# Reordered start-up (weight split, reciprocal, constants wait), one more pipeline step of late finishing on the vector engine, and the final store shared by two DMA queues

A Trainium2 kernel in raw Bass, reviewed for correctness before it was run.

## The reference

~~~python
import numpy as np
import jax
import jax.numpy as jnp
def _softmax(x, axis=-1):
    return jax.nn.softmax(x, axis=axis)
def _gelu(x):
    return jax.nn.gelu(x, approximate=True)
def _silu(x):
    return jax.nn.silu(x)
def _sigmoid(x):
    return jax.nn.sigmoid(x)
def _layernorm(x, axis=-1, eps=1e-5):
    m = jnp.mean(x, axis=axis, keepdims=True)
    v = jnp.var(x, axis=axis, keepdims=True)
    return (x - m) / jnp.sqrt(v + eps)
def _scatter_add(tgt, idx, src, axis=0):
    return tgt.at[idx].add(src)
def _segment_sum(src, seg, n):
    return jax.ops.segment_sum(src, seg, n)
kernel_name = 'mk_adj_preln_d1_adj_256_0c8b20'
def setup_inputs(seed: int = 0):
    np.random.seed(seed)
    _w = jnp.asarray
    def _rec_inputs():
        import jax
        import jax.numpy as jnp
        _gk = jax.random.key(seed)
        x = -0.0002928 + 1 * jax.random.normal(jax.random.fold_in(_gk, 1), (8192, 256), jnp.float32)
        _a = jax.random.bernoulli(jax.random.fold_in(_gk, 2), 0.00195312, (8192, 8192))
        adj = _a.astype(jnp.int32)
        return x, adj
    x, adj = _rec_inputs()
    def _L0_gnn_setup():
        import jax, jax.numpy as jnp
        import numpy as np
        N = 16384
        F_IN = 256
        F_OUT = 256
        key = jax.random.key(seed)
        k1, k2, k3 = jax.random.split(key, 3)
        x = jax.random.normal(k1, (N, F_IN), dtype=jnp.float32)
        adj = jax.random.randint(k2, (N, N), 0, 2, dtype=jnp.int32)
        stdv = np.sqrt(6.0 / (2 * F_IN + F_OUT)).astype(np.float32)
        weight = jax.random.uniform(k3, (2 * F_IN, F_OUT), dtype=jnp.float32, minval=-stdv, maxval=stdv)
        bias = jnp.zeros((F_OUT,), dtype=jnp.float32)
        return {'x': x, 'adj': adj, 'weight': weight, 'bias': bias}
    _L0_gnn_all = _L0_gnn_setup()
    _L0_gnn_in = {k: v for k, v in _L0_gnn_all.items() if k in ('weight', 'bias', )}
    del _L0_gnn_all
    return {
        "x": x,
        "adj": adj,
        "L0_gnn_weight": _L0_gnn_in["weight"],
        "L0_gnn_bias": _L0_gnn_in["bias"],
    }
def reference(x, adj, L0_gnn_weight, L0_gnn_bias):
    import jax
    import jax.numpy as jnp
    def _L0_gnn_ref(x, adj, weight, bias):
        import jax, jax.numpy as jnp
        import numpy as np
        N = 16384
        F_IN = 256
        F_OUT = 256
        a = adj.astype(x.dtype)
        deg = jnp.sum(a, axis=1, keepdims=True)
        x1 = a @ x / deg
        n_x = jnp.concatenate([x1, x], axis=1)
        return n_x @ weight + bias
    h = jnp.maximum(_layernorm(x, axis=-1), 0.0)
    x = x + _L0_gnn_ref(h, adj, L0_gnn_weight, L0_gnn_bias)
    return x
_drawn_inputs = setup_inputs
def setup_inputs(seed=0):
    import zlib
    import numpy as np
    out = dict(_drawn_inputs(seed))
    spreads = {'L0_gnn_bias': (0.0, 0.1)}
    factors = {}
    for name, (base, spread) in spreads.items():
        noise = np.random.default_rng([zlib.crc32(name.encode()), seed]).standard_normal(out[name].shape)
        drawn = base * np.exp(spread * noise) if base else spread * noise
        out[name] = jnp.asarray(drawn.astype(out[name].dtype))
    for name, factor in factors.items():
        out[name] = (out[name] * factor).astype(out[name].dtype)
    return out
~~~

## The kernel before

This version passed the check below.

~~~python
import concourse.bass as bass
from concourse import mybir
from contextlib import ExitStack
def graph_layer_kernel(nc: bass.Bass, x: bass.AP, adj: bass.AP, weight: bass.AP, bias: bass.AP, out: bass.AP):
    fp32, fp16, bf16 = mybir.dt.float32, mybir.dt.float16, mybir.dt.bfloat16
    i32, u32 = mybir.dt.int32, mybir.dt.uint32
    ALU = mybir.AluOpType
    ACT = mybir.ActivationFunctionType
    P = 128
    N, F = x.shape
    FO = weight.shape[1]
    Q = 4
    K = P // Q
    NT = N // P
    PAIRS = NT // 2
    C = N // Q
    FC = F // P
    SCALE = 2.0 ** 11
    EPS = 1e-5
    XB = 4
    NB = NT // XB
    STATS, NORM, RELU, HIGH, LOW, TRANS, EVAC, AGG = 7, 5, 4, 3, 2, 1, -1, -12
    STEPS = range(-STATS, PAIRS - EVAC)
    CAST_AT = {0: 0, 3: 1, 6: 2, 9: 3, 22: 4, 25: 5, 29: 6, 31: 7}
    DEG_AT = 12
    ORDER = [('x', b) for b in range(1, 6)] + [('adj', 0), ('x', 6), ('x', 7), ('adj', 1)] + \
            [('x', b) for b in range(8, NB)]
    assert Q == 4 and F == 256 and FO == 256 and F * SCALE ** 2 < 65504 ** 2 and NB == 16
    adj_v = adj.rearrange("(g t k e) (q c) -> t e q k g c", g=Q, k=K, e=2, q=Q)
    xt_v = out.rearrange("(g t k e) f -> t g k e f", g=Q, k=K, e=2)
    out_v = out.rearrange("(g t k e) f -> t g k e f", g=Q, k=K, e=2)
    xb_v = x.rearrange("(g b t k e) f -> b g k t (e f)", g=Q, b=NB, k=K, e=2)
    z_v = out.rearrange("(g b t k e) f -> b g k t (e f)", g=Q, b=NB, k=K, e=2)
    ctx = ExitStack()
    with ctx:
        def sb(name, shape, dt):
            return ctx.enter_context(nc.sbuf_tensor(name, shape, dt))
        def ps(name, shape, dt):
            return ctx.enter_context(nc.psum_tensor(name, shape, dt))
        def sem(name):
            return ctx.enter_context(nc.semaphore(name))
        gparts = sb("gparts", [P, NT, 2 * F], fp16)
        stage = sb("stage", [P, 2, 2, 2, C], i32)
        cast = sb("cast", [P, 2, C], fp16)
        adjT = sb("adjT", [P, 2, PAIRS, Q, K], u32)
        xlast = sb("xlast", [P, 4 * XB * F], fp32)
        work = sb("work", [P, 8 * F], fp32)
        regions = [adjT[:, 1].rearrange("p t g k -> p (t g k)").bitcast(fp32)] + \
                  [stage[:, 1, h].rearrange("p g c -> p (g c)").bitcast(fp32) for h in range(2)] + [xlast[:, :]]
        xb = [r.rearrange("p (n t f) -> p n t f", n=4, t=XB)[:, i] for r in regions for i in range(4)]
        wsb = xlast[:, 3 * XB * F:].rearrange("p (c s f) -> p c s f", c=FC, s=2)
        hf = work[:, :].rearrange("p (n t f) -> p n t f", n=4, t=2)
        xt = work[:, 0:2 * F].rearrange("p (n f) -> p n f", n=2)
        res = work[:, 2 * F:4 * F].rearrange("p (n f) -> p n f", n=2)
        low = work[:, 4 * F:5 * F]
        aggf = work[:, 5 * F:6 * F]
        zb = work[:, 6 * F:8 * F].rearrange("p (n f) -> p n f", n=2)
        hT = sb("hT", [P, 2, 2, FC, 2, P], fp16)
        wparts = sb("wparts", [P, 2, FC, 2 * FO], fp16)
        biasb = sb("biasb", [P, 2, FO], fp32)
        wmax = sb("wmax", [P, 1], fp32)
        wtop = sb("wtop", [P, 1], fp32)
        wpow = sb("wpow", [P, 1], fp32)
        wrec = sb("wrec", [P, 1], fp32)
        wscale = sb("wscale", [P, 1], fp32)
        unscale = sb("unscale", [P, 1], fp32)
        ident = sb("ident", [P, P], fp16)
        fold = sb("fold", [P, P], bf16)
        gmask = sb("gmask", [P, 3, Q], fp32)
        rowsum = sb("rowsum", [P, 2, Q], fp32)
        rest = sb("rest", [P, 2, Q], fp32)
        sumparts = sb("sumparts", [P, 2, 3, Q], bf16)
        zero = sb("zero", [P, Q], fp32)
        degq = sb("degq", [P, 3 * Q], fp32)
        deg = sb("deg", [P, 1], fp32)
        rdeg = sb("rdeg", [P, 2], fp32)
        stats = sb("stats", [P, 2, XB, 6], fp32)
        mv = sb("mv", [P, NB, XB, 2], fp32)
        var = sb("var", [P, NB, XB], fp32)
        mneg = sb("mneg", [P, NB, XB], fp32)
        std = sb("std", [P, NB, XB], fp32)
        r0 = sb("r0", [P, NB, XB], fp32)
        r1 = sb("r1", [P, NB, XB], fp32)
        rs = sb("rs", [P, NB, XB], fp32)
        nb = sb("nb", [P, NB, XB], fp32)
        p_agg0 = ps("p_agg0", [P, 2 * F], fp32)
        p_deg = ps("p_deg", [P, 512], fp32)
        p_t = [ps(f"p_t{i}", [P, 2, FC, 2, P], fp16) for i in range(2)]
        p_gz = [ps(f"p_gz{i}", [P, 2, 2 * FO], fp32) for i in range(2)]
        p_agg = [p_agg0, p_gz[0][:, 0]]
        adj16 = adjT[:, :, :, :, :].bitcast(fp16).rearrange("p s t g (k e) -> p s t (g k) e", e=2)
        cast32 = cast[:, :, :].bitcast(u32)
        x_in = [sem(f"x_in{b}") for b in range(NB)]
        w_in = sem("w_in")
        bias_in = sem("bias_in")
        staged = [[sem(f"staged{e}{h}") for h in range(2)] for e in range(2)]
        consts = sem("consts")
        cstep = sem("cstep")
        stats_v = sem("stats_v")
        std_ready = sem("std_ready")
        recip_ready = sem("recip_ready")
        wmax_ready = sem("wmax_ready")
        wtop_ready = sem("wtop_ready")
        wscale_ready = sem("wscale_ready")
        w_scaled = sem("w_scaled")
        w_high = sem("w_high")
        w_ready = sem("w_ready")
        norm_ready = sem("norm_ready")
        relu_done = sem("relu_done")
        high_done = sem("high_done")
        h_ready = sem("h_ready")
        hT_done = sem("hT_done")
        hT_ready = sem("hT_ready")
        gz_done = sem("gz_done")
        g_high = sem("g_high")
        z_done = sem("z_done")
        g_ready = sem("g_ready")
        z_sent = [sem(f"z_sent{r}") for r in range(4)]
        cast_done = sem("cast_done")
        group_done = sem("group_done")
        sums_split = sem("sums_split")
        deg_done = sem("deg_done")
        deg_read = sem("deg_read")
        deg_sum = sem("deg_sum")
        rdeg_ready = sem("rdeg_ready")
        agg_done = sem("agg_done")
        low_ready = sem("low_ready")
        agg_sum = sem("agg_sum")
        fin_done = sem("fin_done")
        xt_in = sem("xt_in")
        xt_ready = sem("xt_ready")
        sent = sem("sent")
        last_sent = sem("last_sent")
        split_step = sem("split_step")
        wstep = sem("wstep")
        vstep = sem("vstep")
        def after(eng, s, v):
            if not isinstance(v, int) or v > 0:
                eng.wait_ge(s, v)
        def load_adj(eng, t, e, h, quadrants):
            for q in quadrants:
                eng.dma_start(stage[K * q:K * q + K, e, h, :, :],
                              adj_v[t, e, q, :, 2 * h:2 * h + 2, :]).then_inc(staged[e][h], 16)
        block = ctx.enter_context(nc.Block())
        @block.sync
        def _(sp):
            def load_x(b):
                if b == NB - 1:
                    sp.wait_ge(w_ready, 1)
                for g in (0, 2, 1, 3):
                    sp.dma_start(xb[b][K * g:K * g + K].rearrange("p (t e) f -> p t (e f)", e=2),
                                 xb_v[b, g]).then_inc(x_in[b], 16)
            def store_z(b):
                sp.wait_ge(z_done, 2 * b + 2)
                for g in (0, 2, 1, 3):
                    sp.dma_start(z_v[b, g], xb[b][K * g:K * g + K].rearrange("p (t e) f -> p t (e f)", e=2))\
                      .then_inc(z_sent[b // 4], 16)
            def load_tile(t, e, quadrants=(0, 1)):
                for h in range(2):
                    sp.wait_ge(cast_done, t * 8 + (4 * e + 2 * h + 2 - 8))
                    load_adj(sp, t, e, h, quadrants)
            def load_xt(t):
                after(sp, xt_ready, t)
                for g in range(Q):
                    sp.dma_start(xt[K * g:K * g + K], xt_v[t, g]).then_inc(xt_in, 16)
            load_x(0)
            for s in range(2):
                sp.dma_start(wsb[:, :, s, :], weight.rearrange("(s c p) f -> s p c f", s=2, p=P)[s]).then_inc(w_in, 16)
            for kind, i in ORDER:
                if kind == "x":
                    load_x(i)
                else:
                    load_adj(sp, 0, 0, i, (0, 2, 1, 3))
            for e in range(2):
                sp.dma_start(biasb[:, e], bias.rearrange("(a f) -> a f", a=1).broadcast_to([P, FO]))\
                  .then_inc(bias_in, 16)
            for b in range(NB):
                store_z(b)
                if b in (8, 12):
                    h = (b - 8) // 4
                    sp.wait_ge(z_sent[h + 1], 4 * 16 * Q)
                    load_adj(sp, 0, 1, h, (0, 2, 1, 3))
                if b == 5:
                    load_tile(1, 0, (0, 2, 1, 3))
            for r in range(4):
                sp.wait_ge(z_sent[r], 4 * 16 * Q)
            load_xt(0)
            load_tile(1, 1, (0, 2, 1, 3))
            with sp.Fori(2, PAIRS) as t:
                load_tile(t, 0)
                load_xt(t - 1)
                load_tile(t, 1)
            load_xt(PAIRS - 1)
            for e in range(2):
                sp.wait_ge(fin_done, NT - 1 + e)
                for g in range(Q):
                    sp.dma_start(out_v[PAIRS - 1, g, :, e, :], res[K * g:K * g + K, e, :]).then_inc(last_sent, 16)
            sp.wait_ge(last_sent, 2 * 16 * Q)
        @block.gpsimd
        def _(pool):
            made = [0]
            def step(ins):
                made[0] += 1
                ins.then_inc(cstep, 1)
                pool.wait_ge(cstep, made[0])
            step(pool.memset(ident[:, :], 0.0))
            step(pool.memset(fold[:, :], 0.0))
            step(pool.memset(gmask[:, :, :], 0.0))
            step(pool.memset(zero[:, :], 0.0))
            for m, d in [(ident, 0)] + [(fold, d) for d in range(1 - Q, Q)]:
                step(pool.affine_select(out=m[:, :], in_=m[:, :], compare_op=ALU.not_equal, fill=1.0,
                                        base=-K * d, pattern=[[-1, P]], channel_multiplier=1))
            for g in range(Q):
                last = pool.memset(gmask[K * g:K * g + K, :, g], 1.0)
            last.then_inc(consts, 1)
            def norm_scale(b):
                pool.wait_ge(recip_ready, b + 1)
                step(pool.tensor_tensor(r1[:, b], r0[:, b], r0[:, b], ALU.mult))
                step(pool.tensor_tensor(r1[:, b], r1[:, b], var[:, b], ALU.mult))
                step(pool.tensor_scalar(r1[:, b], r1[:, b], -0.5 * SCALE, 1.5 * SCALE, ALU.mult, ALU.add))
                step(pool.tensor_tensor(rs[:, b], r1[:, b], r0[:, b], ALU.mult))
                pool.tensor_tensor(nb[:, b], mneg[:, b], rs[:, b], ALU.mult).then_inc(norm_ready, 1)
            def low_part(q):
                pool.wait_ge(high_done, q + 1)
                gp = gparts[:, 2 * q:2 * q + 2]
                pool.tensor_tensor(gp[:, :, F:2 * F], hf[:, q % 4], gp[:, :, 0:F], ALU.subtract).then_inc(h_ready, 1)
            def split_sums(t, e):
                pool.wait_ge(cast_done, t * 8 + (4 * e + 4))
                after(pool, deg_done, t * 2 + (e - 1))
                n = t * 8 + 4 * e
                rows, left, parts = rowsum[:, e], rest[:, e], sumparts[:, e]
                pool.tensor_tensor(parts[:, 0], rows, zero[:, :], ALU.add).then_inc(split_step, 1)
                pool.wait_ge(split_step, n + 1)
                pool.tensor_tensor(left, rows, parts[:, 0], ALU.subtract).then_inc(split_step, 1)
                pool.wait_ge(split_step, n + 2)
                pool.tensor_tensor(parts[:, 1], left, zero[:, :], ALU.add).then_inc(split_step, 1)
                pool.wait_ge(split_step, n + 3)
                pool.tensor_tensor(left, left, parts[:, 1], ALU.subtract).then_inc(split_step, 1)
                pool.wait_ge(split_step, n + 4)
                pool.tensor_tensor(parts[:, 2], left, zero[:, :], ALU.add).then_inc(sums_split, 1)
            for p in STEPS:
                if p == 1 - STATS:
                    pool.wait_ge(wmax_ready, 1)
                    pool.partition_all_reduce(wtop[:, :], wmax[:, :], P, bass.bass_isa.ReduceOp.max)\
                        .then_inc(wtop_ready, 1)
                if 0 <= p + LOW < PAIRS:
                    low_part(p + LOW)
                if (p + NORM) % 2 == 0 and 0 <= p + NORM < PAIRS:
                    norm_scale((p + NORM) // 2)
                if p == DEG_AT:
                    split_sums(0, 0)
            def add_bias(t):
                pool.wait_ge(xt_in, t * (16 * Q) + 16 * Q)
                after(pool, fin_done, t * 2)
                pool.tensor_tensor(zb[:, :, :], xt[:, :, :], biasb[:, :, :], ALU.add).then_inc(xt_ready, 1)
            def send(t):
                pool.wait_ge(fin_done, t * 2 + 2)
                for g in range(Q):
                    pool.dma_start(out_v[t, g], res[K * g:K * g + K]).then_inc(sent, 16)
            split_sums(0, 1)
            pool.wait_ge(bias_in, 32)
            add_bias(0)
            split_sums(1, 0)
            split_sums(1, 1)
            send(0)
            with pool.Fori(2, PAIRS) as t:
                add_bias(t - 1)
                split_sums(t, 0)
                split_sums(t, 1)
                send(t - 1)
            add_bias(PAIRS - 1)
            pool.wait_ge(sent, 16 * Q * (PAIRS - 1))
        @block.scalar
        def _(act):
            def sqrt_var(b):
                act.wait_ge(stats_v, b + 1)
                nc.scalar.activation(std[:, b], var[:, b], ACT.Sqrt).then_inc(std_ready, 1)
            def relu(q):
                b = q // 2
                act.wait_ge(norm_ready, b + 1)
                after(act, h_ready, q - 3)
                for e in range(2):
                    i = 2 * (q % 2) + e
                    last = nc.scalar.activation(hf[:, q % 4, e], xb[b][:, i], ACT.Relu,
                                                bias=nb[:, b, i:i + 1], scale=rs[:, b, i:i + 1])
                last.then_inc(relu_done, 1)
            def copy_hT(q):
                act.wait_ge(hT_done, q + 1)
                after(act, gz_done, q - 1)
                nc.scalar.activation(hT[:, q % 2], p_t[q % 2][:, :, :, :, :], ACT.Copy).then_inc(hT_ready, 1)
            def high_g(q):
                act.wait_ge(z_done, q + 1)
                nc.scalar.activation(gparts[:, 2 * q:2 * q + 2, 0:F], p_gz[q % 2][:, :, 0:F], ACT.Copy,
                                     scale=1.0 / (SCALE * F)).then_inc(g_high, 1)
            def cast_group(t, e, g):
                if g % 2 == 0:
                    act.wait_ge(staged[e][g // 2], t * (16 * Q) + 16 * Q)
                after(act, group_done, t * 8 + (4 * e + g - 1))
                if g == 0:
                    after(act, sums_split, t * 2 + (e - 1))
                nc.scalar.activation(cast[:, g % 2], stage[:, e, g // 2, g % 2], ACT.Copy,
                                     accum_out=rowsum[:, e, g:g + 1]).then_inc(cast_done, 1)
            def scale_low(t, e):
                act.wait_ge(agg_done, t * 2 + (e + 1))
                act.wait_ge(rdeg_ready, t * 2 + (e + 1))
                after(act, agg_sum, t * 2 + e)
                nc.scalar.activation(low, p_agg[e][:, F:2 * F], ACT.Copy,
                                     scale=rdeg[:, e:e + 1]).then_inc(low_ready, 1)
            def load_half(t, e, h):
                act.wait_ge(cast_done, t * 8 + (4 * e + 2 * h + 2 - 8))
                load_adj(act, t, e, h, (2, 3))
            def tile(t, e, loading=True):
                cast_group(t, e, 0)
                cast_group(t, e, 1)
                scale_low(t - 1, e)
                if loading:
                    load_half(t + 1, e, 0)
                cast_group(t, e, 2)
                cast_group(t, e, 3)
                if loading:
                    load_half(t + 1, e, 1)
            for p in STEPS:
                if (p + NORM) % 2 == 0 and 0 <= p + NORM < PAIRS:
                    sqrt_var((p + NORM) // 2)
                if p == -NORM + 1:
                    act.wait_ge(wscale_ready, 1)
                    nc.scalar.activation(wsb, wsb, ACT.Copy, scale=wscale[:, 0:1]).then_inc(w_scaled, 1)
                if 0 <= p + TRANS < PAIRS:
                    copy_hT(p + TRANS)
                if 0 <= p + EVAC < PAIRS:
                    high_g(p + EVAC)
                if 0 <= p + RELU < PAIRS:
                    relu(p + RELU)
                if p in CAST_AT:
                    cast_group(0, CAST_AT[p] // Q, CAST_AT[p] % Q)
            tile(1, 0)
            tile(1, 1)
            with act.Fori(2, PAIRS - 1) as t:
                tile(t, 0)
                tile(t, 1)
            tile(PAIRS - 1, 0, loading=False)
            tile(PAIRS - 1, 1, loading=False)
            for e in range(2):
                scale_low(PAIRS - 1, e)
        @block.vector
        def _(dve):
            steps = [0]
            def step(ins):
                steps[0] += 1
                ins.then_inc(vstep, 1)
                dve.wait_ge(vstep, steps[0])
            def norm_stats(q):
                b = q // 2
                if q % 2 == 0:
                    dve.wait_ge(x_in[b], 16 * Q)
                for i in range(2 * (q % 2), 2 * (q % 2) + 2):
                    last = nc.vector.bn_stats(stats[:, b % 2, i], xb[b][:, i])
                step(last)
                if q % 2 == 1:
                    for i in range(XB):
                        last = nc.vector.bn_aggr(mv[:, b, i], stats[:, b % 2, i])
                    step(last)
                    nc.vector.tensor_scalar(var[:, b], mv[:, b, :, 1], EPS, None, ALU.add).then_inc(stats_v, 1)
                    step(nc.vector.tensor_scalar(mneg[:, b], mv[:, b, :, 0], -1.0, None, ALU.mult))
            def recip_std(b):
                dve.wait_ge(std_ready, b + 1)
                nc.vector.reciprocal(r0[:, b], std[:, b]).then_inc(recip_ready, 1)
            def high_part(q):
                dve.wait_ge(relu_done, q + 1)
                nc.vector.tensor_copy(gparts[:, 2 * q:2 * q + 2, 0:F], hf[:, q % 4]).then_inc(high_done, 1)
            def make_z(q):
                dve.wait_ge(gz_done, q + 1)
                z = xb[q // 2][:, 2 * (q % 2):2 * (q % 2) + 2]
                nc.vector.scalar_tensor_tensor(out=z, in0=p_gz[q % 2][:, :, FO:2 * FO], scalar=unscale[:, 0:1],
                                               in1=z, op0=ALU.mult, op1=ALU.add).then_inc(z_done, 1)
            def low_g(q):
                dve.wait_ge(g_high, q + 1)
                gp = gparts[:, 2 * q:2 * q + 2]
                nc.vector.scalar_tensor_tensor(out=gp[:, :, F:2 * F], in0=p_gz[q % 2][:, :, 0:F],
                                               scalar=1.0 / (SCALE * F), in1=gp[:, :, 0:F],
                                               op0=ALU.mult, op1=ALU.subtract).then_inc(g_ready, 1)
            def transpose_group(t, e, g):
                dve.wait_ge(cast_done, t * 8 + (4 * e + g + 1))
                if g == 0:
                    after(dve, agg_done, t * 2 + (e - 1))
                nc.vector.transpose(adjT[:, e, :, g, :], cast32[:, g % 2].rearrange("p (t k) -> p t k", k=K))\
                  .then_inc(group_done, 1)
            def degree(t, e):
                dve.wait_ge(deg_done, t * 2 + (e + 1))
                nc.vector.tensor_tensor(degq[:, :], p_deg[:, 0:3 * Q], gmask[:, :, :].rearrange("p a g -> p (a g)"),
                                        ALU.mult).then_inc(deg_read, 1)
                dve.wait_ge(deg_read, t * 2 + (e + 1))
                nc.vector.reduce_sum(deg[:, :], degq[:, :], axis=mybir.AxisListType.X).then_inc(deg_sum, 1)
                dve.wait_ge(deg_sum, t * 2 + (e + 1))
                nc.vector.reciprocal(rdeg[:, e:e + 1], deg[:, :]).then_inc(rdeg_ready, 1)
            def finish(t, e):
                n = t * 2 + (e + 1)
                dve.wait_ge(low_ready, n)
                nc.vector.scalar_tensor_tensor(out=aggf, in0=p_agg[e][:, 0:F], scalar=rdeg[:, e:e + 1],
                                               in1=low, op0=ALU.mult, op1=ALU.add).then_inc(agg_sum, 1)
                dve.wait_ge(agg_sum, n)
                if e == 0:
                    dve.wait_ge(xt_ready, t + 1)
                    after(dve, sent, t * (16 * Q))
                nc.vector.tensor_tensor(res[:, e], aggf, zb[:, e], ALU.add).then_inc(fin_done, 1)
            def largest_weight():
                dve.wait_ge(w_in, 32)
                nc.vector.tensor_reduce(wmax[:, :], wsb.rearrange("p c s f -> p (c s) f"), mybir.AxisListType.XY,
                                        ALU.max, apply_absolute_value=True).then_inc(wmax_ready, 1)
            def scale_factors():
                dve.wait_ge(wtop_ready, 1)
                step(nc.vector.tensor_scalar(wtop[:, :], wtop[:, :], 2.0 ** -100, None, ALU.max))
                step(nc.vector.tensor_scalar(wpow[:, :].bitcast(i32), wtop[:, :].bitcast(i32), 0x7F800000, None,
                                             ALU.bitwise_and))
                step(nc.vector.reciprocal(wrec[:, :], wpow[:, :]))
                step(nc.vector.tensor_scalar(wscale[:, :], wrec[:, :], 2.0 ** 14, None, ALU.mult))
                nc.vector.tensor_scalar(unscale[:, :], wpow[:, :], 2.0 ** -14 / SCALE, None, ALU.mult)\
                  .then_inc(wscale_ready, 1)
                step(nc.vector.tensor_scalar(gmask[:, :, :], gmask[:, :, :], wscale[:, 0:1], 1.0 / F,
                                             ALU.mult, ALU.mult))
            def split_weight():
                dve.wait_ge(w_scaled, 1)
                wp = wparts.rearrange("p a c (s f) -> p a c s f", s=2)
                nc.vector.tensor_copy(wp[:, 0], wsb).then_inc(w_high, 1)
                dve.wait_ge(w_high, 1)
                nc.vector.tensor_tensor(wp[:, 1], wsb, wp[:, 0], ALU.subtract).then_inc(w_ready, 1)
            def tile(t, e):
                transpose_group(t, e, 0)
                finish(t - 1, e)
                transpose_group(t, e, 1)
                degree(t - 1 + e, 1 - e)
                transpose_group(t, e, 2)
                transpose_group(t, e, 3)
            dve.wait_ge(consts, 1)
            for p in STEPS:
                if p == 1 - STATS:
                    largest_weight()
                if p == 3 - STATS:
                    scale_factors()
                if p == 5 - STATS:
                    split_weight()
                if 0 <= p + EVAC < PAIRS:
                    make_z(p + EVAC)
                if 0 <= p + HIGH < PAIRS:
                    high_part(p + HIGH)
                if 0 <= p + STATS < PAIRS:
                    norm_stats(p + STATS)
                if 0 <= p + EVAC < PAIRS:
                    low_g(p + EVAC)
                if (p + NORM) % 2 == 0 and 0 <= p + NORM < PAIRS:
                    recip_std((p + NORM) // 2)
                if p - 1 in CAST_AT:
                    if CAST_AT[p - 1] == Q:
                        dve.wait_ge(z_sent[0], 4 * 16 * Q)
                    transpose_group(0, CAST_AT[p - 1] // Q, CAST_AT[p - 1] % Q)
                if p == DEG_AT + 2:
                    degree(0, 0)
            for g in range(Q):
                transpose_group(1, 0, g)
            finish(0, 0)
            degree(0, 1)
            tile(1, 1)
            with dve.Fori(2, PAIRS) as t:
                tile(t, 0)
                tile(t, 1)
            finish(PAIRS - 1, 0)
            degree(PAIRS - 1, 1)
            finish(PAIRS - 1, 1)
        @block.tensor
        def _(pe):
            def products(e, tiles):
                for j in tiles:
                    last = nc.tensor.matmul(p_agg[e][:, :], adj16[:, e, j // 2, :, j % 2], gparts[:, j, :],
                                            start=(j == 0), stop=(j == NT - 1))
                if tiles[-1] == NT - 1:
                    last.then_inc(agg_done, 1)
            def degree(t, e):
                pe.wait_ge(sums_split, t * 2 + (e + 1))
                after(pe, deg_read, t * 2 + e)
                nc.tensor.matmul(p_deg[:, 0:3 * Q], fold[:, :], sumparts[:, e].rearrange("p a g -> p (a g)"),
                                 start=True, stop=True).then_inc(deg_done, 1)
            def transpose_h(q):
                pe.wait_ge(h_ready, q + 1)
                after(pe, hT_ready, q - 1)
                for e in range(2):
                    for c in range(FC):
                        for part in range(2):
                            last = nc.tensor.transpose(
                                p_t[q % 2][:, e, c, part, :],
                                gparts[:, 2 * q + e, part * F + c * P:part * F + (c + 1) * P], ident[:, :])
                last.then_inc(hT_done, 1)
            def weigh(q):
                pe.wait_ge(hT_ready, q + 1)
                after(pe, g_ready, q - 1)
                terms = [(c, a, b) for c in range(FC) for a, b in ((0, 0), (1, 0), (0, 1))]
                for e in range(2):
                    for n, (c, a, b) in enumerate(terms):
                        last = nc.tensor.matmul(p_gz[q % 2][:, e], hT[:, q % 2, e, c, a, :], wparts[:, b, c, :],
                                                start=(n == 0), stop=(n == len(terms) - 1))
                last.then_inc(gz_done, 1)
            def tile(t, e, degrees):
                pe.wait_ge(group_done, t * 8 + (4 * e + 4))
                after(pe, agg_sum, t * 2 + (e - 1))
                at = 0
                for j, t_d, e_d in degrees:
                    products(e, range(at, j))
                    degree(t_d, e_d)
                    at = j
                products(e, range(at, NT))
            def steady(t, e):
                tile(t, e, [(56, t + e, 1 - e)])
            pe.wait_ge(consts, 1)
            for p in range(-TRANS, PAIRS - AGG):
                if 0 <= p + TRANS < PAIRS:
                    transpose_h(p + TRANS)
                if p == 0:
                    pe.wait_ge(w_ready, 1)
                if 0 <= p < PAIRS:
                    weigh(p)
                if p == DEG_AT + 1:
                    degree(0, 0)
                q = p + AGG
                if q == 0:
                    pe.wait_ge(group_done, Q)
                if 0 <= q < PAIRS:
                    pe.wait_ge(g_ready, q + 1)
                    products(0, [2 * q, 2 * q + 1])
            tile(0, 1, [(8, 0, 1), (56, 1, 0)])
            steady(1, 0)
            steady(1, 1)
            with pe.Fori(2, PAIRS - 1) as t:
                steady(t, 0)
                steady(t, 1)
            steady(PAIRS - 1, 0)
            tile(PAIRS - 1, 1, [])
_INS = ['x', 'adj', 'L0_gnn_weight', 'L0_gnn_bias']
_OUTS = [((8192, 256), 'float32')]
def kernel(**inputs):
    import numpy as _np
    import concourse.bacc as _bacc
    from concourse import mybir as _mybir
    from concourse.bass_utils import run_bass_kernel_spmd as _run
    nc = _bacc.Bacc("TRN2", target_bir_lowering=False, num_devices=1)
    arrays, args = {}, []
    for name in _INS:
        a = _np.ascontiguousarray(inputs[name])
        arrays[f"in_{name}_dram"] = a
        args.append(nc.dram_tensor(f"in_{name}_dram", a.shape, _mybir.dt.from_np(a.dtype), kind="ExternalInput").ap())
    for i, (shape, dtype) in enumerate(_OUTS):
        dt = _mybir.dt.from_np(_np.dtype(dtype))
        args.append(nc.dram_tensor(f"out_{i}_dram", shape, dt, kind="ExternalOutput").ap())
    graph_layer_kernel(nc, *args)
    r = _run(nc, [arrays], core_ids=[0])
    return r.results[0]["out_0_dram"]
~~~

## The change

The change trims stalls at both ends of the graph-layer kernel. At start-up the vector engine no longer waits for the constants before its first statistics, the reciprocal goes ahead of the next statistics, and the weight split is spread over two steps behind the first activations. In the first tile (e = 0) of tile pair 2, too, all four transposes now go ahead of the previous pair's finish and degree, so that the engine does not idle on the aggregate. The last half tile is stored by the sync and scalar queues together.

~~~diff
--- before.py
+++ after.py
@@ -192,9 +192,9 @@
                 load_tile(t, 1)
             load_xt(PAIRS - 1)
             for e in range(2):
                 sp.wait_ge(fin_done, NT - 1 + e)
-                for g in range(Q):
+                for g in range(Q if e == 0 else Q // 2):
                     sp.dma_start(out_v[PAIRS - 1, g, :, e, :], res[K * g:K * g + K, e, :]).then_inc(last_sent, 16)
             sp.wait_ge(last_sent, 2 * 16 * Q)
         @block.gpsimd
         def _(pool):
@@ -321,17 +321,17 @@
                     load_half(t + 1, e, 1)
             for p in STEPS:
                 if (p + NORM) % 2 == 0 and 0 <= p + NORM < PAIRS:
                     sqrt_var((p + NORM) // 2)
-                if p == -NORM + 1:
-                    act.wait_ge(wscale_ready, 1)
-                    nc.scalar.activation(wsb, wsb, ACT.Copy, scale=wscale[:, 0:1]).then_inc(w_scaled, 1)
                 if 0 <= p + TRANS < PAIRS:
                     copy_hT(p + TRANS)
                 if 0 <= p + EVAC < PAIRS:
                     high_g(p + EVAC)
                 if 0 <= p + RELU < PAIRS:
                     relu(p + RELU)
+                if p == -RELU:
+                    act.wait_ge(wscale_ready, 1)
+                    nc.scalar.activation(wsb, wsb, ACT.Copy, scale=wscale[:, 0:1]).then_inc(w_scaled, 1)
                 if p in CAST_AT:
                     cast_group(0, CAST_AT[p] // Q, CAST_AT[p] % Q)
             tile(1, 0)
             tile(1, 1)
@@ -341,8 +341,11 @@
             tile(PAIRS - 1, 0, loading=False)
             tile(PAIRS - 1, 1, loading=False)
             for e in range(2):
                 scale_low(PAIRS - 1, e)
+            act.wait_ge(fin_done, NT)
+            for g in range(Q // 2, Q):
+                act.dma_start(out_v[PAIRS - 1, g, :, 1, :], res[K * g:K * g + K, 1, :]).then_inc(last_sent, 16)
         @block.vector
         def _(dve):
             steps = [0]
             def step(ins):
@@ -415,53 +418,59 @@
                 step(nc.vector.reciprocal(wrec[:, :], wpow[:, :]))
                 step(nc.vector.tensor_scalar(wscale[:, :], wrec[:, :], 2.0 ** 14, None, ALU.mult))
                 nc.vector.tensor_scalar(unscale[:, :], wpow[:, :], 2.0 ** -14 / SCALE, None, ALU.mult)\
                   .then_inc(wscale_ready, 1)
+                dve.wait_ge(consts, 1)
                 step(nc.vector.tensor_scalar(gmask[:, :, :], gmask[:, :, :], wscale[:, 0:1], 1.0 / F,
                                              ALU.mult, ALU.mult))
-            def split_weight():
-                dve.wait_ge(w_scaled, 1)
+            def split_weight(part):
                 wp = wparts.rearrange("p a c (s f) -> p a c s f", s=2)
-                nc.vector.tensor_copy(wp[:, 0], wsb).then_inc(w_high, 1)
-                dve.wait_ge(w_high, 1)
-                nc.vector.tensor_tensor(wp[:, 1], wsb, wp[:, 0], ALU.subtract).then_inc(w_ready, 1)
+                if part == 0:
+                    dve.wait_ge(w_scaled, 1)
+                    nc.vector.tensor_copy(wp[:, 0], wsb).then_inc(w_high, 1)
+                else:
+                    dve.wait_ge(w_high, 1)
+                    nc.vector.tensor_tensor(wp[:, 1], wsb, wp[:, 0], ALU.subtract).then_inc(w_ready, 1)
             def tile(t, e):
                 transpose_group(t, e, 0)
                 finish(t - 1, e)
                 transpose_group(t, e, 1)
                 degree(t - 1 + e, 1 - e)
                 transpose_group(t, e, 2)
                 transpose_group(t, e, 3)
-            dve.wait_ge(consts, 1)
             for p in STEPS:
                 if p == 1 - STATS:
                     largest_weight()
                 if p == 3 - STATS:
                     scale_factors()
-                if p == 5 - STATS:
-                    split_weight()
                 if 0 <= p + EVAC < PAIRS:
                     make_z(p + EVAC)
                 if 0 <= p + HIGH < PAIRS:
                     high_part(p + HIGH)
+                    if p + HIGH < 2:
+                        split_weight(p + HIGH)
+                if (p + NORM) % 2 == 0 and 0 <= p + NORM < PAIRS:
+                    recip_std((p + NORM) // 2)
                 if 0 <= p + STATS < PAIRS:
                     norm_stats(p + STATS)
                 if 0 <= p + EVAC < PAIRS:
                     low_g(p + EVAC)
-                if (p + NORM) % 2 == 0 and 0 <= p + NORM < PAIRS:
-                    recip_std((p + NORM) // 2)
                 if p - 1 in CAST_AT:
                     if CAST_AT[p - 1] == Q:
                         dve.wait_ge(z_sent[0], 4 * 16 * Q)
                     transpose_group(0, CAST_AT[p - 1] // Q, CAST_AT[p - 1] % Q)
                 if p == DEG_AT + 2:
                     degree(0, 0)
-            for g in range(Q):
-                transpose_group(1, 0, g)
-            finish(0, 0)
-            degree(0, 1)
+            def late_tile(t, e):
+                for g in range(Q):
+                    transpose_group(t, e, g)
+                finish(t - 1, e)
+                degree(t - 1 + e, 1 - e)
+            late_tile(1, 0)
             tile(1, 1)
-            with dve.Fori(2, PAIRS) as t:
+            late_tile(2, 0)
+            tile(2, 1)
+            with dve.Fori(3, PAIRS) as t:
                 tile(t, 0)
                 tile(t, 1)
             finish(PAIRS - 1, 0)
             degree(PAIRS - 1, 1)
~~~

## The check

The check is the build for the chip, then a run in the instruction-level simulator with its race detector on. The run must end, and the outputs must be finite and agree with the reference within bounds. The ways it can end:

A. it passes
B. a data race: two accesses to the same memory (SBUF, PSUM or DRAM) that nothing orders, a PSUM bank conflict among them
C. a semaphore race: a wait that different increments can meet, or an increment or clear that is not ordered with a wait and can change what the wait sees
D. deadlock or hang: instructions wait on each other for ever, whether the build finds the cycle, the simulator stops, or the run times out
E. NaN or inf turns up in an output or on the way
F. wrong values: finite, but they differ from the reference by more than the check allows
G. a read of memory that was never written or still holds another tile's data, or an access out of bounds
H. the build refuses the kernel: no space, an operand or instruction that the hardware rules do not allow, or a check of the builder such as low-precision accumulation
I. the chip stops the program with an error

## The review, before the run

**Final store, `last_sent` and `res`.** SP now issues 4 DMAs for e=0 and 2 for e=1. ACT issues g=2 and g=3 for e=1. That is 8 × 16 = 128, which is exactly `sp.wait_ge(last_sent, 2 * 16 * Q)`, so only the complete set meets the wait.

ACT waits `fin_done >= NT` = 64, the total over 32 pairs × 2, so `res[:, 1]` is written before it is read. The earlier read of those DRAM rows by `load_xt(31)` is ordered through `xt_in`, `add_bias(31)`, `xt_ready`, `finish(31, 0)` and `fin_done`.

SP's e=0 rows and ACT's e=1 rows interleave in DRAM and are unordered across two queues, but they share no byte. Only a detector working on bounding ranges would object.

**Start-up cycle hunt (p from -7).**
- DVE at -6 raises `wmax_ready` and `stats_v`=1. Pool at -6 raises `wtop_ready`.
- ACT at -5 runs `sqrt_var(0)`. DVE at -5 runs `recip_std(0)`. Pool at -5 runs `norm_scale(0)`.
- DVE at -4 runs `scale_factors` and raises `wscale_ready`. ACT at -4 runs `relu(0)`, which needs only `norm_ready` 1, and then scales `wsb`.
- DVE at -3 runs `high_part(0)`, then `split_weight(0)` on `w_scaled`. DVE at -2 runs `split_weight(1)` on `w_high` and raises `w_ready`.

No step waits on a later one. The calls land at `p + HIGH` = 0 and 1, once each.

**`wsb` reuse.** It aliases `xb[15]`. `load_x(15)` still waits `w_ready`, which follows both split reads and the ACT scaling. PE reads `wparts` only after `w_ready`.

**`recip_std` before `norm_stats`.** `recip_std(b)` runs at p=2b-5, and `stats_v`=b+1 comes from `norm_stats(2b+1)` at p=2b-6. It now needs ACT to have finished step p-1 earlier in the DVE step. `high_part(p+3)` already needs that step's `relu`, so the only addition is a possible `cast_group` at p-1.

The worst case is p=23 with cast 4 at ACT step 22, which needs `staged[1][0]`. That load follows `store_z(8)`, needing `z_done` 18 from DVE p=18, and `z_sent[1]`. There is no cycle. `mneg` still has its `step` wait before the reciprocal, so Pool's read stays ordered.

**`consts`.** Before `degree`, DVE touches only `gmask` among the Pool constants, and the wait now sits directly before that write. PE keeps its own wait for `ident` and `fold`.

**`late_tile(2, 0)`, the place deserving the least trust.**
- `transpose_group(2, 0, 0)` needs `agg_done` 3, from PE `steady(1, 0)`. That tile contains `degree(1, 1)`, which needs `sums_split` 4 and `deg_read` 3. Both come from work up to DVE `tile(1, 1)`.
- Casts 2 and 3 need `group_done` 17 and 18, the first two transposes of this tile. Between casts 1 and 2, ACT runs `scale_low(1, 0)`, needing `agg_done` 3, `rdeg_ready` 3 and `agg_sum` 2. `degree(1, 0)` and `finish(0, 1)` in `tile(1, 1)` supply the last two.
- `finish(1, 0)` needs `low_ready` 3, `xt_ready` 2 and `sent` 64. Pool's `add_bias(1)` needs `xt_in` 128 and `fin_done` 2, and `send(0)` precedes it.
- `degree(1, 1)` needs `deg_done` 4, already given by `steady(1, 0)`.
- PE `steady(1, 1)` stops at product 56 for `deg_read` 4. Nothing ahead of that `degree` on DVE waits for `steady(1, 1)`, so it resolves.
- PE `steady(2, 0)` still waits `agg_sum` 3 before reusing `p_agg[0]`, and PE `degree(2, 0)` waits `deg_read` 4 before rewriting `p_deg`. The Trainium skill (PSUM page) says engines must be kept apart per bank and quadrant; these waits do so.

**Loop bounds.** Tiles 1 and 2 are now explicit and `Fori(3, PAIRS)` covers 3..31. Each finish, degree and transpose still occurs once, in semaphore order.

**Other checks.** `rdeg[:, 1]` is rewritten only after `finish(0, 1)` saw `low_ready` 2. `vstep` counts follow program order. Arithmetic, dtypes and shapes are unchanged, and no new memory is read.

Chances: A 92%, B 3%, C 1%, D 2%, E 0.3%, F 0.7%, G 0.4%, H 0.5%, I 0.1%.

Forecast: A

## The result

The version failed with a data race.

~~~text
RaceCondition: Serialization hazard (Pool instruction with Q7 core 0 writing SBUF partitions 32-47 then Pool instruction with Q7 core 2 writing SBUF partitions 32-47): the earlier instruction is Pool instruction #19 and engine Pool is only synchronized with Pool instructions through #17 when the current instruction issues; two Q7 cores both reading, or both writing, the same 16 SBUF partitions at the same time can corrupt data and hang the Pool engine (seen on trn2 hardware). Make the Pool engine wait for the earlier instruction's completion before it issues the current one.
Earlier instruction:
I-386 :  PL Memset out=[dt.float32@gmask_set+385:[[12, 32], [4, 3]]] mode=Const constant=1065353216 
Current instruction:
I-390 :  PL PartitionAllReduce wait:S[wmax_ready]>=1 out=[dt.float32@wtop_set:[[1, 128], [1, 1]]] in=[dt.float32@wmax_set:[[1, 128], [1, 1]]] isa_opcode=240 verify=True op_name=PartitionAllReduce _channels=128 _reduce_op=ReduceOp.max  update:S[wtop_ready]++1
~~~

## The repair

A later version passed the same check. Against the failing version:

~~~diff
--- before.py
+++ after.py
@@ -240,6 +240,7 @@
                 pool.tensor_tensor(parts[:, 2], left, zero[:, :], ALU.add).then_inc(sums_split, 1)
             for p in STEPS:
                 if p == 1 - STATS:
+                    pool.wait_ge(consts, 1)
                     pool.wait_ge(wmax_ready, 1)
                     pool.partition_all_reduce(wtop[:, :], wmax[:, :], P, bass.bass_isa.ReduceOp.max)\
                         .then_inc(wtop_ready, 1)
~~~

## Why

**The fault.** The change removes `dve.wait_ge(consts, 1)` from the top of the vector program. It puts the wait back inside `scale_factors`, after `dve.wait_ge(wtop_ready, 1)`. The old wait had guarded more than the vector engine's own use of `gmask`. It had also ordered Pool against itself.

Pool's set-up sends its first memsets and every `affine_select` through `step`, which waits on `cstep` after each instruction. The last four memsets do not use `step`:

`last = pool.memset(gmask[K * g:K * g + K, :, g], 1.0)`

Only the fourth signals, through `last.then_inc(consts, 1)`, and Pool itself never waits on `consts`.

Pool's next instruction comes at `p == 1 - STATS`. At `p = -7` neither `low_part` nor `norm_scale` is in range. At `p = -6` Pool runs `pool.wait_ge(wmax_ready, 1)` and then `pool.partition_all_reduce(...)`.

**Before the change.** The chain was: `gmask` memsets, `consts`, the vector engine's first wait, `largest_weight`, `wmax_ready`, then the Pool all-reduce. Pool was synchronised with its own memsets by way of the vector engine.

**After the change.** `largest_weight` needs only `w_in` and what precedes it on the vector engine, so `wmax_ready` no longer says anything about the memsets. The relocated wait cannot help. It stands behind `wtop_ready`, which the all-reduce itself raises.

**The message.** `gmask` is `[P, 3, Q]`, so a row is 12 elements. Offset 385 is 32 × 12 + 1, which is partition 32, column g = 1. I-386 is therefore the second unstepped memset, on partitions 32 to 63.

If the tool numbers consecutively, #19 is g = 1, #18 is g = 0, and #17 is the last `affine_select` that went through `step`. That fits "only synchronized with Pool instructions through #17". I-390 lists a single wait, `S[wmax_ready]>=1`.

The two instructions share no bytes: one writes `gmask`, the other reads `wmax` and writes `wtop`. The hazard is that different Q7 cores work on the same 16 partitions. The message has core 0 writing partitions 32-47 for the memset and core 2 for the 128-partition all-reduce. This suggests that cores are counted from an instruction's start partition. On that reading the g = 0 memset uses the same cores as the all-reduce on its partitions, and g = 1 is the first to clash. The output does not state this rule.

**The repair.** The one added line, `pool.wait_ge(consts, 1)` before the all-reduce, makes Pool wait for the completion of its last memset. This restores the lost edge directly, so it is a cure and not a silencing of the check. It also leaves the vector engine free to start its statistics before the constants are ready. That the wait on the fourth memset covers the three before it rests on the passing run, and on the version before, which relied on the same single signal.

The repair differs from the failing version by that line alone. The shared final store, the split `split_weight`, the earlier `recip_std`, the later weight scaling and `late_tile` all stay and pass, so they have no part in the fault. With the new wait, the `consts` wait in `scale_factors` is implied by `wtop_ready`; removing it is not run.

**Not settled.** The evidence does not show how close in time the memsets and the all-reduce came. It also does not show what the output would have been had the run gone on.

## On a chip

It could do harm: the tool message says that such an overlap of two Q7 cores on the same partitions can corrupt data and hang the Pool engine, as seen on trn2 hardware. The Trainium skill's GPSIMD Engine Reference supports the premise that consecutive Pool instructions are no barrier between the cores. No chip run is shown, and harm needs a memset to be still running on one core when another core starts the all-reduce.

## The review in hindsight

The step that fell short is "Before `degree`, DVE touches only `gmask` among the Pool constants, and the wait now sits directly before that write." What it says is true, but it treated the removed wait as protection for direct accesses to the constants, by the vector engine and by PE, which keeps its own wait. It did not ask which later signals had carried `consts` onward, back to Pool among others.

The review also wrote "Pool at -6 raises `wtop_ready`" while hunting for cycles. It did not look at what Pool had issued just before, or at what Pool had waited for.

The code shows the lost order; the exact rule that makes it a race comes from the tool message. The four `gmask` memsets bypass `step`, no Pool line waits on `consts`, and the all-reduce waits only on `wmax_ready`. After the change, `largest_weight` raises that semaphore ahead of the moved wait. Because the buffers differ, a search by shared bytes finds nothing here; the question had to be asked by partitions and Q7 cores.

The least trust was placed in `late_tile(2, 0)`, which the passing repair leaves untouched. The remaining checks on the store, the weight split and `late_tile` agree with that run.

## What to carry to other kernels

When a wait is moved later, list every semaphore its engine raises between the old place and the new one. Each of these used to carry the waited-for event to its own waiters, the producing engine included. On GpSimd, program order does not order the Q7 cores against each other: where two instructions can have different cores both reading, or both writing, the same 16 partitions, the later one needs a wait for the earlier one's completion or an explicit drain, even when the two touch different buffers. Look first at instructions left out of a step-and-wait helper with only the last one signalling.
